# Two small VectorE working buffers, the search's `low` and the first router logits product, moved from SBUF into spare columns of the miscellaneous PSUM tensor

A Trainium2 kernel in raw Bass, reviewed for correctness before it was run.

## The reference

~~~python
import numpy as np
import jax
import jax.numpy as jnp
def _softmax(x, axis=-1):
    return jax.nn.softmax(x, axis=axis)
def _gelu(x):
    return jax.nn.gelu(x, approximate=True)
def _silu(x):
    return jax.nn.silu(x)
def _sigmoid(x):
    return jax.nn.sigmoid(x)
def _layernorm(x, axis=-1, eps=1e-05):
    m = jnp.mean(x, axis=axis, keepdims=True)
    v = jnp.var(x, axis=axis, keepdims=True)
    return (x - m) / jnp.sqrt(v + eps)
def _scatter_add(tgt, idx, src, axis=0):
    return tgt.at[idx].add(src)
def _segment_sum(src, seg, n):
    return jax.ops.segment_sum(src, seg, n)
kernel_name = 'mk_xattn_ffn_d1_seqx_r4_51acaf'
def setup_inputs(seed: int=0):
    np.random.seed(seed)
    _w = jnp.asarray
    def _rec_inputs():
        import jax
        import jax.numpy as jnp
        _rk = jax.random.key(seed)
        x = -0.0002928 + 1 * jax.random.normal(jax.random.fold_in(_rk, 1), (8, 512, 256), jnp.float32)
        _lenS = 512 - jax.random.randint(jax.random.fold_in(_rk, 7), (8,), 0, max(1, 512 // 4) + 1, jnp.int32)
        _lenS2 = 64 - jax.random.randint(jax.random.fold_in(_rk, 8), (8,), 0, max(1, 64 // 4) + 1, jnp.int32)
        _ctx_1024P = jax.random.normal(jax.random.fold_in(_rk, 11), (8, 16, 256), jnp.float32)
        _ctx_1024c = jax.random.dirichlet(jax.random.fold_in(_rk, 511), 0.3 * jnp.ones((16,), jnp.float32), (8, 64))
        _ctx_1024t = jnp.einsum('bsk,bkd->bsd', _ctx_1024c, _ctx_1024P)
        _ctx_1024t = _ctx_1024t * jax.lax.rsqrt(jnp.mean(jnp.square(_ctx_1024t)) + 1e-12) * 0.953939
        ctx_1024 = -1.39393e-06 + 0.999914 * (_ctx_1024t + 0.3 * jax.random.normal(jax.random.fold_in(_rk, 611), (8, 64, 256), jnp.float32))
        _validS = jnp.arange(512)[None, :] < _lenS[:, None]
        _validS2 = jnp.arange(64)[None, :] < _lenS2[:, None]
        _causal = jnp.tril(jnp.ones((512, 512), dtype=bool))
        mask_BxSxS2_ff1 = jnp.where(jnp.ones((8, 512, 64), dtype=bool), 1.0, 0.0).astype(jnp.float32)
        return (x, ctx_1024, mask_BxSxS2_ff1)
    x, ctx_1024, mask_BxSxS2_ff1 = _rec_inputs()
    def _L0_xattn_setup():
        import jax, jax.numpy as jnp
        import numpy as np
        B, S, D, H = (2, 512, 256, 16)
        DK = D // H
        key = jax.random.key(seed)
        ks = jax.random.split(key, 12)
        sc = 1.0 / np.sqrt(D)
        return {'target': jax.random.normal(ks[0], (B, S, D), jnp.float32), 'source': jax.random.normal(ks[1], (B, S, D), jnp.float32), 'memory': jax.random.normal(ks[2], (B, S, D), jnp.float32), 'mask': jnp.ones((B, S, S), jnp.float32), 'WQ': jax.random.normal(ks[3], (D, D), jnp.float32) * sc, 'bQ': jnp.zeros((D,), jnp.float32), 'WK': jax.random.normal(ks[4], (D, D), jnp.float32) * sc, 'bK': jnp.zeros((D,), jnp.float32), 'WV': jax.random.normal(ks[5], (D, D), jnp.float32) * sc, 'bV': jnp.zeros((D,), jnp.float32), 'Wp': jax.random.normal(ks[6], (D, D), jnp.float32) * sc, 'bp': jnp.zeros((D,), jnp.float32)}
    _L0_xattn_all = _L0_xattn_setup()
    _L0_xattn_in = {k: v for k, v in _L0_xattn_all.items() if k in ('WQ', 'bQ', 'WK', 'bK', 'WV', 'bV', 'Wp', 'bp')}
    del _L0_xattn_all
    def _L0_ffn_setup():
        import jax, jax.numpy as jnp
        import numpy as np
        NUM_EXPERTS = 8
        HIDDEN = 256
        D_FF = 1024
        SCALE = 0.8
        SPARSITY = 0.1
        def _perturb_attractive(w, scale=SCALE, sparsity=SPARSITY):
            a = jnp.abs(w)
            flat = a.ravel()
            n = flat.shape[0]
            k = max(1, int(n * sparsity / 2))
            s = jnp.sort(flat)
            thr_bot = s[k - 1]
            thr_top = s[n - k]
            tier = jnp.where(a >= thr_top, -1.0, jnp.where(a <= thr_bot, 1.0, 0.0))
            return w + scale * w * tier
        def _stack_expert_params(w):
            pw = _perturb_attractive(w)
            return jnp.concatenate([w[None], jnp.broadcast_to(pw, (NUM_EXPERTS - 1,) + w.shape)], axis=0)
        key = jax.random.key(seed)
        ks = jax.random.split(key, 6)
        B, S, H, F, E = (2, 512, HIDDEN, D_FF, NUM_EXPERTS)
        return {'x': jax.random.normal(ks[0], (B, S, H), dtype=jnp.float32), 'W1': jax.random.normal(ks[1], (H, F), dtype=jnp.float32) * (1.0 / np.sqrt(H)), 'b1': jax.random.normal(ks[2], (F,), dtype=jnp.float32) * 0.02, 'W2': jax.random.normal(ks[3], (F, H), dtype=jnp.float32) * (1.0 / np.sqrt(F)), 'b2': jax.random.normal(ks[4], (H,), dtype=jnp.float32) * 0.02, 'ln_gamma': jnp.ones((H,), dtype=jnp.float32), 'ln_beta': jnp.zeros((H,), dtype=jnp.float32), 'Wr': jax.random.normal(ks[5], (H, E), dtype=jnp.float32) * (1.0 / np.sqrt(H)), 'br': jnp.zeros((E,), dtype=jnp.float32)}
    _L0_ffn_all = _L0_ffn_setup()
    _L0_ffn_in = {k: v for k, v in _L0_ffn_all.items() if k in ('W1', 'b1', 'W2', 'b2', 'ln_gamma', 'ln_beta', 'Wr', 'br')}
    del _L0_ffn_all
    return {'x': x, 'ctx_1024': ctx_1024, 'mask_BxSxS2_ff1': mask_BxSxS2_ff1, 'L0_xattn_WQ': _L0_xattn_in['WQ'], 'L0_xattn_bQ': _L0_xattn_in['bQ'], 'L0_xattn_WK': _L0_xattn_in['WK'], 'L0_xattn_bK': _L0_xattn_in['bK'], 'L0_xattn_WV': _L0_xattn_in['WV'], 'L0_xattn_bV': _L0_xattn_in['bV'], 'L0_xattn_Wp': _L0_xattn_in['Wp'], 'L0_xattn_bp': _L0_xattn_in['bp'], 'L0_ffn_W1': _L0_ffn_in['W1'], 'L0_ffn_b1': _L0_ffn_in['b1'], 'L0_ffn_W2': _L0_ffn_in['W2'], 'L0_ffn_b2': _L0_ffn_in['b2'], 'L0_ffn_ln_gamma': _L0_ffn_in['ln_gamma'], 'L0_ffn_ln_beta': _L0_ffn_in['ln_beta'], 'L0_ffn_Wr': _L0_ffn_in['Wr'], 'L0_ffn_br': _L0_ffn_in['br']}
def reference(x, ctx_1024, mask_BxSxS2_ff1, L0_xattn_WQ, L0_xattn_bQ, L0_xattn_WK, L0_xattn_bK, L0_xattn_WV, L0_xattn_bV, L0_xattn_Wp, L0_xattn_bp, L0_ffn_W1, L0_ffn_b1, L0_ffn_W2, L0_ffn_b2, L0_ffn_ln_gamma, L0_ffn_ln_beta, L0_ffn_Wr, L0_ffn_br):
    import jax
    import jax.numpy as jnp
    def _L0_xattn_ref(target, source, memory, mask, WQ, bQ, WK, bK, WV, bV, Wp, bp):
        import jax, jax.numpy as jnp
        import numpy as np
        B, S, D, H = (2, 512, 256, 16)
        DK = D // H
        b = target.shape[0]
        Q = (target @ WQ + bQ).reshape(b, H, -1, DK)
        K = (source @ WK + bK).reshape(b, H, -1, DK)
        V = (memory @ WV + bV).reshape(b, H, -1, DK)
        scale = jnp.asarray(K.shape[-1], jnp.float32) ** 0.5
        QK_T = jnp.einsum('bhqd,bhkd->bhqk', Q, K)
        QK_T = QK_T * mask[:, None, :, :]
        attn = jax.nn.softmax(QK_T, axis=-1) / scale
        out = jnp.einsum('bhqk,bhkd->bhqd', attn, V)
        out = out.transpose(0, 2, 1, 3).reshape(b, -1, D)
        return out @ Wp + bp
    def _L0_ffn_ref(x, W1, b1, W2, b2, ln_gamma, ln_beta, Wr, br):
        import jax, jax.numpy as jnp
        import numpy as np
        NUM_EXPERTS = 8
        HIDDEN = 256
        D_FF = 1024
        SCALE = 0.8
        SPARSITY = 0.1
        def _perturb_attractive(w, scale=SCALE, sparsity=SPARSITY):
            a = jnp.abs(w)
            flat = a.ravel()
            n = flat.shape[0]
            k = max(1, int(n * sparsity / 2))
            s = jnp.sort(flat)
            thr_bot = s[k - 1]
            thr_top = s[n - k]
            tier = jnp.where(a >= thr_top, -1.0, jnp.where(a <= thr_bot, 1.0, 0.0))
            return w + scale * w * tier
        def _stack_expert_params(w):
            pw = _perturb_attractive(w)
            return jnp.concatenate([w[None], jnp.broadcast_to(pw, (NUM_EXPERTS - 1,) + w.shape)], axis=0)
        mu = jnp.mean(x, axis=-1, keepdims=True)
        var = jnp.mean(jnp.square(x - mu), axis=-1, keepdims=True)
        h = (x - mu) * jax.lax.rsqrt(var + 1e-05) * ln_gamma + ln_beta
        logits = jnp.einsum('bsh,he->bse', h, Wr) + br
        probs = jax.nn.softmax(logits, axis=-1)
        W1s = _stack_expert_params(W1)
        b1s = _stack_expert_params(b1)
        W2s = _stack_expert_params(W2)
        b2s = _stack_expert_params(b2)
        pre = jnp.einsum('bsh,ehf->besf', x, W1s) + b1s[None, :, None, :]
        act = jax.nn.gelu(pre)
        y = jnp.einsum('besf,efh->besh', act, W2s) + b2s[None, :, None, :]
        out = jnp.einsum('bse,besh->bsh', probs, y)
        return out
    x = x + _L0_xattn_ref(_layernorm(x, axis=-1), ctx_1024, ctx_1024, mask_BxSxS2_ff1, L0_xattn_WQ, L0_xattn_bQ, L0_xattn_WK, L0_xattn_bK, L0_xattn_WV, L0_xattn_bV, L0_xattn_Wp, L0_xattn_bp)
    x = x + _L0_ffn_ref(_layernorm(x, axis=-1), L0_ffn_W1, L0_ffn_b1, L0_ffn_W2, L0_ffn_b2, L0_ffn_ln_gamma, L0_ffn_ln_beta, L0_ffn_Wr, L0_ffn_br)
    return x
_drawn_inputs = setup_inputs
def setup_inputs(seed=0):
    import zlib
    import numpy as np
    out = dict(_drawn_inputs(seed))
    spreads = {'L0_xattn_bQ': (0.0, 0.1),
     'L0_xattn_bK': (0.0, 0.1),
     'L0_xattn_bV': (0.0, 0.442),
     'L0_xattn_bp': (0.0, 0.1),
     'L0_ffn_ln_gamma': (1.0, 0.6),
     'L0_ffn_ln_beta': (0.0, 0.8),
     'L0_ffn_br': (0.0, 0.8)}
    factors = {'L0_ffn_b1': 6.481, 'L0_ffn_b2': 3.768}
    for name, (base, spread) in spreads.items():
        noise = np.random.default_rng([zlib.crc32(name.encode()), seed]).standard_normal(out[name].shape)
        drawn = base * np.exp(spread * noise) if base else spread * noise
        out[name] = jnp.asarray(drawn.astype(out[name].dtype))
    for name, factor in factors.items():
        out[name] = (out[name] * factor).astype(out[name].dtype)
    return out
~~~

## The kernel before

This version passed the check below.

Parts that the change does not touch are left out, as marked.

~~~python
from contextlib import ExitStack
import concourse.bass as bass
from concourse import mybir
ALU = mybir.AluOpType
ACT = mybir.ActivationFunctionType
AX = mybir.AxisListType
F32 = mybir.dt.float32
F32R = mybir.dt.float32r
BF16 = mybir.dt.bfloat16
U16 = mybir.dt.uint16
U32 = mybir.dt.uint32
P = 128
EPS = 1e-5
SPARSITY = 0.1
SCALE = 0.8
BITS = (15, 16)
AHEAD = 3
class Signal:
    def __init__(self, handle, per):
        self.handle, self.per = handle, per
    def at(self, batch, count=None):
        return (batch + 1) * self.per + (self.per if count is None else count)
def build_program(nc, x, ctx_in, mask, WQ, bQ, WK, bK, WV, bV, Wp, bp,
                  W1, b1, W2, b2, gamma, beta, Wr, br, out):
    B, S, D = x.shape
    CT = ctx_in.shape[1]
    F = W1.shape[1]
    E = Wr.shape[1]
    H = 16
    DK = D // H
    NT = S // P
    DC = D // P
    FC = F // P
    HH = H // 2
    R = S // H
    C = S // R
    CC = C // NT
    G = H // 2
    VW = 2 * DK + 2
    KC = B * CT // P
# ... lines 41 to 44 left out
    SEARCH_N = [D * F, D * F, D * F, D * F, F, F, D, D]
    RANKS = [rank(n, s % 2 == 0) for s, n in enumerate(SEARCH_N)]
    NS = len(RANKS)
    WN = D * F // P
    ctx = ExitStack()
    def sb(name, shape, dt=F32):
        return ctx.enter_context(nc.sbuf_tensor(name, shape, dt))
    def sig(name, per=1):
        s = Signal(ctx.enter_context(nc.semaphore(name)), per)
        signals.append(s)
        return s
    def sem(name):
        return ctx.enter_context(nc.semaphore(name))
    signals = []
    ps_s, ps_l, ps_y, ps_m = (ctx.enter_context(nc.psum_tensor(f"ps_{n}", [P, 2, 512], F32)) for n in "slym")
    q_scr = nc.dram_tensor("q_scr", [2, B, H, DK, C, R], F32, kind="Internal").ap()
    v_scr = nc.dram_tensor("v_scr", [B, CT, D], F32, kind="Internal").ap()
    k_scr = nc.dram_tensor("k_scr", [B, CT, D], F32, kind="Internal").ap()
    kh_scr = nc.dram_tensor("kh_scr", [B, P, 2 * DC * CT], F32, kind="Internal").ap()
    xt_scr = nc.dram_tensor("xt_scr", [B, P, DC * S], F32, kind="Internal").ap()
    acc_scr = nc.dram_tensor("acc_scr", [B, P, NT * (D + 1)], F32, kind="Internal").ap()
    def view(region, start, *shape):
        n = 1
        for d in shape:
            n *= d
        ap = region[:, start:start + n]
        if len(shape) == 1:
            return ap
        names = "abc"[:len(shape)]
        return ap.rearrange("p (" + " ".join(names) + ") -> p " + " ".join(names), **dict(zip(names[1:], shape[1:])))
    region_a = sb("region_a", [P, 6 * H * CT])
    region_b = sb("region_b", [P, 2 * WN])
    region_c = [sb(f"region_c_{n}", [P, 4 * S], F32R) for n in ("hi", "lo")]
    region_d = [sb(f"region_d_{n}", [P, DC * S], F32R) for n in ("hi", "lo")]
    stage = view(region_a, 0, 4 * DC * D)
    ctxt = view(region_a, 4 * DC * D, KC, D)
    kv = view(region_a, 4 * DC * D + KC * D, 2, KC, D)
    kk = view(region_a, 4 * DC * D + 3 * KC * D, KC, D)
    sc = view(region_a, 0, NT, H * CT)
    pT = view(region_a, 4 * H * CT, 2, G * P)
    wraw = view(region_b, 0, 2, WN)
    x2T = view(region_b, 0, DC, S)
    g = view(region_b, DC * S, 4, S)
    keep = view(region_b, DC * S + 4 * S, NT, D)
    wagain = view(region_a, 0, 2, WN)
    tier = view(region_a, 2 * WN, WN)
    cT = [view(r, 0, DC, B * CT) for r in region_c]
    kT = [view(r, DC * B * CT, DC, B * CT) for r in region_c]
    gs = [view(r, 0, 4, S) for r in region_c]
    wkv = [view(r, 0, 2, DC, D) for r in region_d]
    oT = [view(r, 0, DC, S) for r in region_d]
    ident = sb("ident", [P, P])
    ones = sb("ones", [P, P])
    ones_bf = sb("ones_bf", [P, 2], BF16)
    mhalf = sb("mhalf", [P, NT])
    epsb = sb("epsb", [P, NT])
    wqp = [sb(f"wqp_{n}", [P, 2, DC, D], F32R) for n in ("hi", "lo")]
    bq = sb("bq", [P, DC])
    rows = sb("rows", [P, 3, D])
    bkb, bvb, bpb = (rows[:, n, :] for n in range(3))
    w1s = [sb(f"w1_{n}", [P, DC * F], F32R) for n in ("hi", "lo")]
    w2s = [sb(f"w2_{n}", [P, FC * D], F32R) for n in ("hi", "lo")]
    bias = sb("bias", [P, 2, FC + DC])
    b2row = sb("b2row", [P, 2, D])
    gam = sb("gam", [P, DC])
    bet = sb("bet", [P, DC])
    wr = sb("wr", [P, DC, E])
    gw = sb("gw", [P, DC, E])
    bw = sb("bw", [P, DC, E])
    brb = sb("brb", [P, E])
    rc = sb("rc", [P, E])
    key = sb("key", [P, 4, WN], U16)
    skey = sb("skey", [P, 4, FC], U16)
    ind = [sb(f"ind{n}", [P, WN], BF16) for n in range(4)]
    sind = sb("sind", [P, 4, FC])
    sabs = sb("sabs", [P, FC + DC])
    ranks = sb("ranks", [P, NS])
    prefix = sb("prefix", [P, NS])
    cand = sb("cand", [P, NS])
    low = sb("low", [P, NS])
    half = sb("half", [P, 2])
    below = sb("below", [P, NS])
    cnt = sb("cnt", [P, NS])
    fail = sb("fail", [P, NS])
    fcnt = sb("fcnt", [P, NS])
    smark = sb("smark", [P, 4, FC], U16)
    thr = sb("thr", [P, NS, 2], U16)
    xa = sb("xa", [P, NT, D])
    x2 = sb("x2", [P, NT, D])
    mk = sb("mk", [P, NT, CT])
    stat = sb("stat", [P, NT, 6])
    mv = [sb(f"mv{n}", [P, NT, 2]) for n in range(2)]
    var = [sb(f"var{n}", [P, NT]) for n in range(2)]
    rstd = [sb(f"rstd{n}", [P, NT]) for n in range(2)]
    nmean = [sb(f"nmean{n}", [P, NT]) for n in range(2)]
    shiftby = [sb(f"shiftby{n}", [P, NT]) for n in range(2)]
    rvar = sb("rvar", [P, NT])
    rrstd = sb("rrstd", [P, NT])
    carry = sb("carry", [P, 1])
    tick = sb("tick", [P, 1])
    xh = [xa, sb("xh1", [P, NT, D])]
    xhT = [sb(f"xhT_{n}", [P, DC, S], F32R) for n in ("hi", "lo")]
    qn = [sb(f"qn_{n}", [P, DC, S], F32R) for n in ("hi", "lo")]
    qs = [sb(f"qs_{n}", [P, DC, S], F32R) for n in ("hi", "lo")]
    kbd = sb("kbd", [P, 2, DC, HH, CT], F32R)
    vbd = sb("vbd", [P, G, VW])
    mx = sb("mx", [P, NT, H])
    rs = sb("rs", [P, 2, H])
    on = sb("on", [P, NT, D])
    x2s = [sb(f"x2s_{n}", [P, DC, S], F32R) for n in ("hi", "lo")]
    lg = sb("lg", [P, NT, E])
    lt = sb("lt", [P, NT, E])
    lmx = sb("lmx", [P, NT])
    s8 = sb("s8", [P, NT])
    s7 = sb("s7", [P, NT])
    p0 = sb("p0", [P, NT])
    acc = sb("acc", [P, NT, D + 1])
    ld_w4 = [sem(f"ld_w{n}") for n in "qkvp"]
    ld_bq = sem("ld_bq")
    ld_route = sem("ld_route")
    ld_row = [sem(f"ld_row_{n}") for n in ("bk", "bv", "bp")]
    ld_ctx = sem("ld_ctx")
    ld_w = [sem(f"ld_w{n}") for n in "12"]
    ld_b = sem("ld_b12")
    ld_b2row = sem("ld_b2row")
    ld_again = [sem(f"ld_again_{n}") for n in range(2)]
    consts_ready = sem("consts_ready")
    eye_ready = sem("eye_ready")
    proj_hi = [sem(f"proj_hi_{n}") for n in "qkvp"]
    proj_lo = [sem(f"proj_lo_{n}") for n in "qkvp"]
    ctx_turned = sem("ctx_turned")
    ctx_hi = sem("ctx_hi")
    ctx_lo = sem("ctx_lo")
    kv_product = sem("kv_product")
    kv_biased = sem("kv_biased")
    kv_out = sem("kv_out")
    kk_in = sem("kk_in")
    k0_lo_in = sem("k0_lo_in")
    k_turned = sem("k_turned")
    k_hi = sem("k_hi")
    k_lo = sem("k_lo")
    kh_out = sem("kh_out")
    w_hi = sem("w_hi")
    w_lo = sem("w_lo")
    route_w = sem("route_w")
    route_sum = sem("route_sum")
    route_ready = sem("route_ready")
    key_ready = sem("key_ready")
    state_ready = sem("state_ready")
    key_mark = sem("key_mark")
    thr_ready = sem("thr_ready")
    tier_step = sem("tier_step")
    pw_ready = sem("pw_ready")
    pw_hi = sem("pw_hi")
    pw_lo = sem("pw_lo")
# ... lines 200 to 206 left out
    below_step = sig("below_step")
    cand_step = sig("cand_step")
    low_step = sig("low_step")
    half_step = sig("half_step")
    x_in = sig("x_in", 16)
# ... lines 212 to 247 left out
    r_rstd = sig("r_rstd")
    r_step = sig("r_step", 4)
    r_exp = sig("r_exp")
    r_sum = sig("r_sum", 3)
# ... lines 252 to 265 left out
    def three(eng, out_ap, a, b, first=True, last=True):
        eng.matmul(out_ap, a[0], b[0], start=first, stop=False)
        eng.matmul(out_ap, a[0], b[1], start=False, stop=False)
        return eng.matmul(out_ap, a[1], b[0], start=False, stop=last)
    def wait(eng, signal, batch, count=None):
        value = signal.at(batch, count)
        if not (isinstance(value, int) and value <= 0):
# ... lines 273 to 278 left out
    TURN = (BITS[0] - AHEAD) // 4
# ... lines 280 to 294 left out
    def _(sp):
# ... lines 296 to 335 left out
        def load_row(n, v):
            sp.dma_start(rows[:, n, :], v.rearrange("(a d) -> a d", a=1).to_broadcast([P, D])).then_inc(ld_row[n], 16)
        with nc.allow_non_contiguous_dma(reason="small vectors laid out by partition"):
            sp.dma_start(ctxt[:], ctx_in.rearrange("b t d -> (b t) d").rearrange("(k p) d -> p k d", p=P)).then_inc(ld_ctx, 16)
# ... lines 340 to 352 left out
            load_w(3, Wp)
            sp.dma_start(b2row[:, 0, :], b2.rearrange("(a d) -> a d", a=1).to_broadcast([P, D])).then_inc(ld_b2row, 16)
            sp.dma_start(gam[:], gamma.rearrange("(c p) -> p c", p=P)).then_inc(ld_route, 16)
            sp.dma_start(bet[:], beta.rearrange("(c p) -> p c", p=P)).then_inc(ld_route, 16)
            sp.dma_start(wr[:], Wr.rearrange("(c p) e -> p c e", p=P)).then_inc(ld_route, 16)
            sp.dma_start(brb[:], br.rearrange("(a e) -> a e", a=1).to_broadcast([P, E])).then_inc(ld_route, 16)
        sp.wait_ge(kv_biased, KC)
        sp.dma_start(k_scr.rearrange("b t d -> (b t) d").rearrange("(k p) d -> p k d", p=P), kv[:, 0]).then_inc(kv_out, 16)
# ... lines 361 to 434 left out
    def _(pe):
# ... lines 436 to 480 left out
        def values(b, j):
            wait(pe, pT_ready, b, j + 1)
            if j == 0:
                wait(pe, v_in, b)
                wait(pe, r_step, b - 1, 1)
            else:
                wait(pe, o_norm, b, j)
            for n in range(G):
                mm = pe.matmul(ps_m[:, 0, n * VW:(n + 1) * VW], pT[:, j % 2, n * P:(n + 1) * P], vbd[:, n, :],
                               start=True, stop=True)
            mm.then_inc(o_product.handle, 1)
# ... lines 492 to 516 left out
        def router(b, t):
            if t == 0:
                wait(pe, x2T_ready, b)
            for c in range(DC):
                mm = pe.matmul(ps_m[:, 0, t * E:(t + 1) * E], x2T[:, c, t * P:(t + 1) * P], gw[:, c, :],
                               start=c == 0, stop=c == DC - 1)
            if t == NT - 1:
# ... lines 524 to 548 left out
        def count(k, s):
            wait(pe, below_step, k - 1)
            wait(pe, ind_ready, k, s + 1)
            for c in range(WN // P):
                mm = pe.matmul(ps_m[:, 1, s:s + 1], ind[s][:, c * P:(c + 1) * P], ones_bf[:, 0:1],
                               start=c == 0, stop=c == WN // P - 1)
            mm.then_inc(ind_counted.handle, 1)
        def total(k):
            wait(pe, cnt_ready, k)
            pe.matmul(ps_m[:, 1, NS:2 * NS], ones[:], cnt[:], start=True, stop=True).then_inc(total_ready.handle, 1)
        def keys_values(n, dst):
            pe.wait_ge(proj_lo[n + 1], 1)
# ... lines 561 to 568 left out
        for c in range(DC):
            for k in range(KC):
                mm = pe.transpose(ps_m[:, c, k * P:(k + 1) * P], ctxt[:, k, c * P:(c + 1) * P], ident[:])
        mm.then_inc(ctx_turned, 1)
        pe.wait_ge(ctx_lo, 1)
# ... lines 574 to 603 left out
        for c in range(DC):
            mm = pe.matmul(ps_m[:, 0, 0:E], ones[:], bw[:, c, :], start=c == 0, stop=c == DC - 1)
        mm.then_inc(route_sum, 1)
        for s in range(4):
# ... lines 608 to 708 left out
    def _(act):
# ... lines 710 to 735 left out
        def router_exp(b):
            wait(act, r_step, b)
            act.activation(lt[:], lg[:], ACT.Exp).then_inc(r_exp.handle, 1)
        def gelu(e, b, f):
            s = ex[e]
# ... lines 741 to 751 left out
        act.wait_ge(ctx_turned, 1)
        act.activation(cT[0], ps_m[:], ACT.Copy).then_inc(ctx_hi, 1)
        high_queries_input(0)
        act.wait_ge(ld_w[0], 16)
# ... lines 756 to 809 left out
    def _(pool):
# ... lines 811 to 819 left out
        pool.wait_ge(eye_ready, 2)
        root = float(DK) ** 0.5
        pool.memset(vbd[0:CT, :, 2 * DK:2 * DK + 1], root).then_inc(eye_ready, 1)
        pool.wait_ge(eye_ready, 3)
# ... lines 824 to 826 left out
        def rsqrt(n, b):
# ... lines 828 to 830 left out
            wait(pool, s["rstd"], b)
            pool.tensor_tensor(shiftby[n][:], nmean[n][:], rstd[n][:], ALU.mult).then_inc(s["shift"].handle, 1)
        def normalise(n, b, src, *tiles):
            s = ln[n]
            if 0 in tiles:
                wait(pool, s["shift"], b)
                wait(pool, xT_turned if n == 0 else x2_turned, b - 1)
                pool.tensor_tensor(tick[:], mhalf[:, 0:1], mhalf[:, 0:1], ALU.add)
            for t in tiles:
                pool.tensor_scalar(xh[n][:, t, :], src[:, t, :], rstd[n][:, t:t + 1], shiftby[n][:, t:t + 1],
                                   ALU.mult, ALU.add).then_inc(s["xhat"].handle, 1)
        def shift(b, j):
            wait(pool, s_max, b, j + 1)
            m = sc[:, j, :].rearrange("p (h k) -> p h k", k=CT)
            pool.tensor_tensor(m, m, mx[:, j, :].unsqueeze(2).to_broadcast([P, H, CT]), ALU.subtract).then_inc(s_shifted.handle, 1)
        def router_rsqrt(b):
            wait(pool, r_step, b - 1, 1)
            pool.tensor_tensor(rvar[:], rstd[1][:], rstd[1][:], ALU.mult).then_inc(r_var.handle, 1)
            wait(pool, r_var, b, 1)
            pool.tensor_tensor(rvar[:], rvar[:], mv[1][:, :, 1], ALU.mult).then_inc(r_var.handle, 1)
            wait(pool, r_var, b, 2)
            pool.tensor_tensor(rvar[:], rvar[:], epsb[:], ALU.add).then_inc(r_var.handle, 1)
            wait(pool, r_var, b)
            pool.tensor_tensor(rrstd[:], rvar[:], mhalf[:], ALU.pow).then_inc(r_rstd.handle, 1)
        def bias_residual(b):
            wait(pool, xr_in, b)
            for t in range(NT):
                i = pool.tensor_tensor(x2[:, t, :], x2[:, t, :], bpb, ALU.add)
            i.then_inc(xr_biased.handle, 1)
        def low_part(e, b, f):
            s = ex[e]
            wait(pool, s["g_hi"], b, f + 1)
            wait(pool, s["y_step"], b if f >= 4 else b - 1, f - 3 if f >= 4 else f + 5)
            pool.tensor_tensor(gs[1][:, f % 4, :], g[:, f % 4, :], gs[0][:, f % 4, :].bitcast(F32), ALU.subtract).then_inc(s["g_lo"].handle, 1)
        rsqrt(0, 0)
        normalise(0, 0, xa, 0, 1, 2, 3)
        for n, ws in enumerate((w1s, w2s)):
            pool.wait_ge(w_hi, n + 1)
            pool.tensor_tensor(ws[1][:], wraw[:, n, :], ws[0][:].bitcast(F32), ALU.subtract).then_inc(w_lo, 1)
        shift(0, 0)
        shift(0, 1)
# ... lines 872 to 874 left out
        def body(i, rnd, first=False, last=False, turn=False):
            more = not isinstance(i, int) or i + 2 < B
            def low(f):
                if not first:
                    low_part(0, i - 1, f)
            shift(i, 2)
            shift(i, 3)
            bias_residual(i)
            low(0)
            if more:
                rsqrt(0, i + 2)
            low(1)
            if more:
                normalise(0, i + 2, xa, 0)
            low(2)
            low(3)
            low(4)
            low(5)
            if more:
                normalise(0, i + 2, xa, 1)
# ... lines 895 to 899 left out
            if more:
                normalise(0, i + 2, xa, 2)
            low(6)
            low(7)
            if more:
                normalise(0, i + 2, xa, 3)
# ... lines 906 to 910 left out
        pipeline(pool, body, last_expert)
    @block.vector
    def _(dve):
        def split(dst, src, hi_signal, hi_value, lo_signal):
            dve.tensor_copy(dst[0], src).then_inc(hi_signal, 1)
            dve.wait_ge(hi_signal, hi_value)
            dve.tensor_tensor(dst[1], src, dst[0].bitcast(F32), ALU.subtract).then_inc(lo_signal, 1)
        def stats(n, b, src):
            s = ln[n]
            for t in range(NT):
                dve.bn_stats(stat[:, t, :], src[:, t, :]).then_inc(s["stats"].handle, 1)
            wait(dve, s["stats"], b)
            dve.memset(carry[:], 0.0)
            for t in range(NT):
                dve.bn_aggr(mv[n][:, t, :], stat[:, t, :]).then_inc(s["mean"].handle, 1)
            wait(dve, s["mean"], b)
            dve.tensor_scalar(var[n][:], mv[n][:, :, 1], EPS, None, ALU.add).then_inc(s["var"].handle, 1)
            dve.tensor_scalar(nmean[n][:], mv[n][:, :, 0], -1.0, None, ALU.mult).then_inc(s["var"].handle, 1)
        def low_queries_input(b):
            wait(dve, xT_hi, b)
            dve.tensor_tensor(xhT[1][:], ps_s[:], xhT[0][:].bitcast(F32), ALU.subtract).then_inc(xT_lo.handle, 1)
        def low_queries(b):
            for m in range(DC):
                wait(dve, q_hi, b, m + 1)
                dve.scalar_tensor_tensor(qn[1][:, m, :], ps_s[:, m, :], bq[:, m:m + 1], qn[0][:, m, :].bitcast(F32),
                                         ALU.add, ALU.subtract).then_inc(q_lo.handle, 1)
        def low_x2(b):
            wait(dve, ex[0]["x2_hi"], b)
            dve.tensor_tensor(x2s[1][:], x2T, x2s[0][:].bitcast(F32), ALU.subtract).then_inc(ex[0]["x2_lo"].handle, 1)
        def mask_scores(b, j, n):
            m = sc[:, j, :].rearrange("p (h k) -> p h k", k=CT)
            if j == 0 and n == 0:
                wait(dve, mask_in, b)
            wait(dve, p_turned, b - 1, j + 1)
            wait(dve, s_product, b, DC * j + n + 1)
            dve.tensor_tensor(m[:, n * HH:(n + 1) * HH], ps_s[:, n, :].rearrange("p (h k) -> p h k", k=CT),
                              mk[:, j, :].unsqueeze(1).to_broadcast([P, HH, CT]), ALU.mult).then_inc(s_masked.handle, 1)
        def top_scores(b, j):
            wait(dve, s_masked, b, DC * (j + 1))
            dve.tensor_reduce(mx[:, j, :], sc[:, j, :].rearrange("p (h k) -> p h k", k=CT), AX.X, ALU.max).then_inc(s_max.handle, 1)
        def normalise_output(b, j):
            o = ps_m[:, 0, 0:G * VW].rearrange("p (g v) -> p g v", v=VW)
            wait(dve, o_product, b, j + 1)
            dve.reciprocal(rs[:, j % 2, :].rearrange("p (g o) -> p g o", o=2), o[:, :, 2 * DK:VW]).then_inc(o_recip.handle, 1)
            wait(dve, o_recip, b, j + 1)
            if j == 0:
                wait(dve, o_turned, b - 1)
            for a in range(2):
                i = dve.tensor_tensor(
                    on[:, j, :].rearrange("p (g v) -> p g v", v=2 * DK)[:, :, a * DK:(a + 1) * DK],
                    o[:, :, a * DK:(a + 1) * DK],
                    rs[:, j % 2, :].rearrange("p (g o) -> p g o", o=2)[:, :, a:a + 1].to_broadcast([P, G, DK]), ALU.mult)
            i.then_inc(o_norm.handle, 1)
        def low_output(b):
            wait(dve, oT_hi, b)
            dve.tensor_tensor(oT[1], ps_s[:], oT[0].bitcast(F32), ALU.subtract).then_inc(oT_lo.handle, 1)
        def add_residual(b):
            wait(dve, xr_biased, b)
            for n in range(2):
                wait(dve, a_product, b, n + 1)
                half_x2 = x2[:, 2 * n:2 * n + 2, :].rearrange("p t d -> p (t d)")
                dve.tensor_tensor(half_x2, ps_s[:, n, :], half_x2, ALU.add).then_inc(x2_ready.handle, 1)
            wait(dve, x2_ready, b)
        def split_x2(b):
            wait(dve, xt_in, b)
            if isinstance(b, int) and b == 0:
                wait(dve, ex[0]["h_product"], B - 1)
            else:
                wait(dve, ex[1]["h_product"], b - 1)
            split([t[:] for t in x2s], x2T, ex[1]["x2_hi"].handle, ex[1]["x2_hi"].at(b), ex[1]["x2_lo"].handle)
        def over(ap):
            return ap.unsqueeze(2).to_broadcast([P, NT, E])
        def logits(b):
            wait(dve, r_product, b)
            wait(dve, r_rstd, b)
            dve.tensor_tensor(lg[:], ps_m[:, 0, 0:NT * E].rearrange("p (t e) -> p t e", e=E), over(rrstd[:]), ALU.mult).then_inc(r_step.handle, 1)
            wait(dve, r_step, b, 1)
            dve.tensor_tensor(lg[:], lg[:], rc[:].unsqueeze(1).to_broadcast([P, NT, E]), ALU.add).then_inc(r_step.handle, 1)
            wait(dve, r_step, b, 2)
            dve.tensor_reduce(lmx[:], lg[:], AX.X, ALU.max).then_inc(r_step.handle, 1)
            wait(dve, r_step, b, 3)
            dve.tensor_tensor(lg[:], lg[:], over(lmx[:]), ALU.subtract).then_inc(r_step.handle, 1)
        def probabilities(b):
            wait(dve, r_exp, b)
            dve.tensor_reduce(s8[:], lt[:], AX.X, ALU.add).then_inc(r_sum.handle, 1)
            dve.tensor_reduce(s7[:], lt[:, :, 1:E], AX.X, ALU.add).then_inc(r_sum.handle, 1)
            wait(dve, r_sum, b, 2)
            dve.reciprocal(s8[:], s8[:]).then_inc(r_sum.handle, 1)
            wait(dve, r_sum, b)
            wait(dve, ex[0]["acc_io"], b - 1)
            dve.tensor_tensor(p0[:], lt[:, :, 0], s8[:], ALU.mult).then_inc(r_probs.handle, 1)
            dve.tensor_tensor(acc[:, :, D], s7[:], s8[:], ALU.mult).then_inc(r_probs.handle, 1)
        def base(e, b):
            s = ex[e]
            if e == 0:
                wait(dve, r_probs, b)
                wait(dve, keep_in, b)
            else:
                wait(dve, s["acc_io"], b)
            for t in range(NT):
                weight = p0[:, t:t + 1] if e == 0 else acc[:, t, D:D + 1]
                onto = keep[:, t, :] if e == 0 else acc[:, t, 0:D]
                dve.scalar_tensor_tensor(onto, b2row[:, e, :], weight, onto, ALU.mult, ALU.add).then_inc(s["based"].handle, 1)
        def mix(e, b):
            s = ex[e]
            wait(dve, s["y_step"], b)
            wait(dve, s["based"], b)
            for t in range(NT):
                weight = p0[:, t:t + 1] if e == 0 else acc[:, t, D:D + 1]
                onto = keep[:, t, :] if e == 0 else acc[:, t, 0:D]
                dve.scalar_tensor_tensor(acc[:, t, 0:D], ps_y[:, t // 2, (t % 2) * D:(t % 2) * D + D], weight, onto,
                                         ALU.mult, ALU.add).then_inc(s["mixed"].handle, 1)
        def halfword(ap, upper):
            return ap.bitcast(U16).rearrange("p (n two) -> p n two", two=2)[:, :, upper]
        small = [(slice(0, FC), slice(0, FC)), (slice(0, FC), slice(0, FC)),
                 (slice(0, DC), slice(FC, FC + DC)), (slice(0, DC), slice(FC, FC + DC))]
        key_of = [[0, 0, 1, 1], [0, 2, 1, 3]]
        def compare(k, rnd, s):
            wait(dve, cand_step, k - 1)
            wait(dve, ind_counted, k - 1, s + 1)
            dve.tensor_scalar(ind[s][:], key[:, key_of[rnd][s], :], cand[:, s:s + 1], None, ALU.is_le).then_inc(ind_ready.handle, 1)
        def compare_small(k):
            dve.tensor_tensor(sind[:], skey[:], cand[:, 4:NS].unsqueeze(2).to_broadcast([P, 4, FC]), ALU.is_le).then_inc(sind_ready.handle, 1)
        def compares(k, rnd):
            for s in range(4):
                compare(k, rnd, s)
            compare_small(k)
        def counts(k):
            wait(dve, total_ready, k - 1)
            wait(dve, sind_ready, k)
            dve.tensor_reduce(cnt[:, 4:NS], sind[:], AX.X, ALU.add).then_inc(cnt_ready.handle, 1)
            wait(dve, ind_counted, k)
            dve.tensor_copy(cnt[:, 0:4], ps_m[:, 1, 0:4]).then_inc(cnt_ready.handle, 1)
        def decide(k):
            wait(dve, total_ready, k)
            totals = ps_m[:, 1, NS:2 * NS]
            dve.tensor_tensor(fail[:], totals, ranks[:], ALU.is_lt).then_inc(failed.handle, 1)
            wait(dve, failed, k)
            wait(dve, low_step, k - 1)
            wait(dve, half_step, k - 1)
            dve.scalar_tensor_tensor(cand[:], fail[:], half[:, 0:1], low[:], ALU.mult, ALU.add).then_inc(cand_step.handle, 1)
            dve.tensor_tensor(fcnt[:], totals, fail[:], ALU.mult).then_inc(below_step.handle, 1)
            wait(dve, cand_step, k)
            dve.tensor_scalar(low[:], cand[:], half[:, 1:2], None, ALU.subtract).then_inc(low_step.handle, 1)
            wait(dve, below_step, k)
            dve.tensor_tensor(below[:], below[:], fcnt[:], ALU.max)
            wait(dve, low_step, k)
            dve.tensor_scalar(half[:], half[:], 0.5, None, ALU.mult).then_inc(half_step.handle, 1)
        def start_round(bits):
            dve.memset(below[:], 0.0).then_inc(state_ready, 1)
            dve.memset(cand[:], float(2 ** (bits - 1) - 1)).then_inc(state_ready, 1)
            dve.memset(low[:], float(2 ** (bits - 2) - 1)).then_inc(state_ready, 1)
            dve.memset(half[:, 0:1], float(2 ** (bits - 1))).then_inc(state_ready, 1)
            dve.memset(half[:, 1:2], float(2 ** (bits - 3))).then_inc(state_ready, 1)
        def take_prefix():
            dve.tensor_scalar(prefix[:], cand[:], 0.5, None, ALU.add).then_inc(state_ready, 1)
        def second_round():
            wait(dve, cand_step, BITS[0] - 1)
            wait(dve, half_step, BITS[0] - 1)
            wait(dve, ind_counted, BITS[0] - 1)
            take_prefix()
            dve.wait_ge(state_ready, NS + 6)
            marks = 1
            for n in range(2):
                dve.wait_ge(key_ready, 8 + 2 * n)
                for s in range(2):
                    dve.tensor_scalar(ind[s][:].bitcast(U16), key[:, n, :], prefix[:, 2 * n + s:2 * n + s + 1], 65535.0,
                                      ALU.not_equal, ALU.mult).then_inc(key_mark, 1)
                marks += 2
                dve.wait_ge(key_mark, marks)
                dve.tensor_tensor(key[:, n, :], ind[0][:].bitcast(U16), key[:, 2 + n, :], ALU.max).then_inc(key_ready, 1)
                dve.tensor_tensor(key[:, 2 + n, :], ind[1][:].bitcast(U16), key[:, 2 + n, :], ALU.max).then_inc(key_ready, 1)
            for s, (sk, v) in enumerate(small):
                mark = smark[:, s, sk]
                dve.tensor_scalar(mark, skey[:, s, sk], prefix[:, 4 + s:5 + s], 65535.0, ALU.not_equal, ALU.mult).then_inc(key_mark, 1)
                marks += 1
                dve.wait_ge(key_mark, marks)
                dve.tensor_tensor(skey[:, s, sk], mark, halfword(bias[:, 0, v], 0), ALU.max).then_inc(key_ready, 1)
            dve.tensor_copy(thr[:, :, 1], prefix[:]).then_inc(thr_ready, 1)
            dve.tensor_tensor(ranks[:], ranks[:], below[:], ALU.subtract).then_inc(state_ready, 1)
            dve.wait_ge(thr_ready, 1)
            dve.wait_ge(state_ready, NS + 7)
            start_round(BITS[1])
            dve.wait_ge(state_ready, NS + 12)
            dve.wait_ge(key_ready, 16)
        def split_projection(n, dst):
            dve.wait_ge(ld_w4[n], 16)
            src = stage[:, n * DC * D:(n + 1) * DC * D].rearrange("p (c d) -> p c d", d=D)
            if n == 0:
                src = src.rearrange("p c (h d) -> p c d h", d=DK)
                dst = [w.rearrange("p c (d h) -> p c d h", d=DK) for w in dst]
            for c in range(DC):
                dve.tensor_copy(dst[0][:, c], src[:, c]).then_inc(proj_hi[n], 1)
            dve.wait_ge(proj_hi[n], DC)
            for c in range(DC):
                i = dve.tensor_tensor(dst[1][:, c], src[:, c], dst[0][:, c].bitcast(F32), ALU.subtract)
            i.then_inc(proj_lo[n], 1)
        def bias_context(n, src, row):
            dve.wait_ge(ld_row[n], 16)
            for k in range(KC):
                dve.wait_ge(kv_product, n * KC + 2 * (k // 2) + 2)
                dve.tensor_tensor(kv[:, n, k, :], src[:, k // 2, (k % 2) * D:(k % 2) * D + D], row, ALU.add).then_inc(kv_biased, 1)
        def keys_of(n):
            dve.wait_ge(ld_w[n], 16)
            dve.tensor_scalar(key[:, n, :], halfword(wraw[:, n, :], 1), 0x7FFF, None, ALU.bitwise_and).then_inc(key_ready, 1)
        dve.memset(skey[:], 65535.0).then_inc(key_mark, 1)
        split_projection(1, [w[:, 0] for w in wkv])
        dve.wait_ge(ctx_hi, 1)
        dve.tensor_tensor(cT[1], ps_m[:], cT[0].bitcast(F32), ALU.subtract).then_inc(ctx_lo, 1)
        wait(dve, x_in, 0)
        stats(0, 0, xa)
        split_projection(0, [w[:, 0] for w in wqp])
        bias_context(0, ps_l, bkb)
        split_projection(2, [w[:, 1] for w in wkv])
        low_queries_input(0)
        split_projection(3, [w[:, 1] for w in wqp])
        low_queries(0)
        bias_context(1, ps_y, bvb)
        keys_of(0)
        keys_of(1)
        dve.wait_ge(ld_b, 32)
        dve.wait_ge(key_mark, 1)
        for s, (sk, v) in enumerate(small):
            dve.tensor_scalar(skey[:, s, sk], halfword(bias[:, 0, v], 1), 0x7FFF, None, ALU.bitwise_and).then_inc(key_ready, 1)
        for s, r in enumerate(RANKS):
            dve.memset(ranks[:, s:s + 1], float(r)).then_inc(state_ready, 1)
        start_round(BITS[0])
        dve.wait_ge(state_ready, NS + 5)
        dve.wait_ge(key_ready, 6)
        compares(0, 0)
        dve.wait_ge(k_hi, 1)
        dve.tensor_tensor(kT[1], ps_l[:], kT[0].bitcast(F32), ALU.subtract).then_inc(k_lo, 1)
        counts(0)
        dve.wait_ge(ld_route, 64)
        for c in range(DC):
            dve.tensor_scalar(bw[:, c, :], wr[:, c, :], bet[:, c:c + 1], None, ALU.mult).then_inc(route_w, 1)
            dve.tensor_scalar(gw[:, c, :], wr[:, c, :], gam[:, c:c + 1], None, ALU.mult).then_inc(route_w, 1)
        mask_scores(0, 0, 0)
        mask_scores(0, 0, 1)
# ... lines 1150 to 1164 left out
        dve.wait_ge(route_sum, 1)
        dve.tensor_tensor(rc[:], ps_m[:, 0, 0:E], brb[:], ALU.add).then_inc(route_ready, 1)
        counts(2)
        wait(dve, x_in, 1)
# ... lines 1169 to 1249 left out
        def perturb(dst, w, mag, tr, s, done):
            limit = thr[:].rearrange("p s two -> p (s two)").bitcast(F32)
            def done_then(ins):
                steps[0] += 1
                ins.then_inc(tier_step, 1)
                dve.wait_ge(tier_step, steps[0])
            done_then(dve.tensor_scalar(mag.bitcast(U32), w.bitcast(U32), 0x7FFFFFFF, None, ALU.bitwise_and))
            done_then(dve.tensor_scalar(tr, mag, limit[:, s:s + 1], -2.0, ALU.is_ge, ALU.mult))
            done_then(dve.scalar_tensor_tensor(tr, mag, limit[:, s + 1:s + 2], tr, ALU.is_le, ALU.add))
            done_then(dve.tensor_scalar(tr, tr, -1.0, SCALE, ALU.max, ALU.mult))
            dve.scalar_tensor_tensor(dst, tr, 1.0, w, ALU.add, ALU.mult).then_inc(done, 1)
        def last_expert():
            wait(dve, cand_step, sum(BITS) - 1)
            take_prefix()
            dve.wait_ge(state_ready, NS + 13)
            dve.tensor_copy(thr[:, :, 0], prefix[:]).then_inc(thr_ready, 1)
            dve.wait_ge(thr_ready, 2)
# ... lines 1267 to 1287 left out
        def perturbed_expert(b, first=False):
# ... lines 1289 to 1292 left out
            for f in range(FC):
                wait(dve, s["g_hi"], b, f + 1)
                wait(dve, s["y_step"], b if f >= 4 else b - 1, f - 3 if f >= 4 else f + 5)
                dve.tensor_tensor(gs[1][:, f % 4, :], g[:, f % 4, :], gs[0][:, f % 4, :].bitcast(F32), ALU.subtract).then_inc(s["g_lo"].handle, 1)
            base(1, b)
        perturbed_expert(0, first=True)
# ... lines 1299 to 1302 left out
_INS = ["x", "ctx_1024", "mask_BxSxS2_ff1", "L0_xattn_WQ", "L0_xattn_bQ", "L0_xattn_WK", "L0_xattn_bK",
        "L0_xattn_WV", "L0_xattn_bV", "L0_xattn_Wp", "L0_xattn_bp", "L0_ffn_W1", "L0_ffn_b1", "L0_ffn_W2",
        "L0_ffn_b2", "L0_ffn_ln_gamma", "L0_ffn_ln_beta", "L0_ffn_Wr", "L0_ffn_br"]
def kernel(**inputs):
# ... lines 1307 to 1311 left out
    for name in _INS:
        a = np.ascontiguousarray(inputs[name])
        arrays["in_" + name] = a
        args.append(nc.dram_tensor("in_" + name, a.shape, mybir.dt.from_np(a.dtype), kind="ExternalInput").ap())
    args.append(nc.dram_tensor("out_x", inputs["x"].shape, F32, kind="ExternalOutput").ap())
# ... lines 1317 to 1319 left out
~~~

## The change

The change uses columns of `ps_m` that no matmul addresses after the context transposes. The threshold search's `low` goes next to the counts and totals in bank 1. The first router product goes to `lgr` at the tail of bank 0, and the bias add then brings it back to `lg` in SBUF. The arithmetic, the semaphores and the step counts stay as they were.

~~~diff
--- before.py
+++ after.py
@@ -120,9 +120,10 @@
     sabs = sb("sabs", [P, FC + DC])
     ranks = sb("ranks", [P, NS])
     prefix = sb("prefix", [P, NS])
     cand = sb("cand", [P, NS])
-    low = sb("low", [P, NS])
+    low = ps_m[:, 1, 2 * NS:3 * NS]
+    lgr = ps_m[:, 0, 512 - NT * E:512].rearrange("p (t e) -> p t e", e=E)
     half = sb("half", [P, 2])
     below = sb("below", [P, NS])
     cnt = sb("cnt", [P, NS])
     fail = sb("fail", [P, NS])
@@ -982,11 +983,11 @@
             return ap.unsqueeze(2).to_broadcast([P, NT, E])
         def logits(b):
             wait(dve, r_product, b)
             wait(dve, r_rstd, b)
-            dve.tensor_tensor(lg[:], ps_m[:, 0, 0:NT * E].rearrange("p (t e) -> p t e", e=E), over(rrstd[:]), ALU.mult).then_inc(r_step.handle, 1)
+            dve.tensor_tensor(lgr, ps_m[:, 0, 0:NT * E].rearrange("p (t e) -> p t e", e=E), over(rrstd[:]), ALU.mult).then_inc(r_step.handle, 1)
             wait(dve, r_step, b, 1)
-            dve.tensor_tensor(lg[:], lg[:], rc[:].unsqueeze(1).to_broadcast([P, NT, E]), ALU.add).then_inc(r_step.handle, 1)
+            dve.tensor_tensor(lg[:], lgr, rc[:].unsqueeze(1).to_broadcast([P, NT, E]), ALU.add).then_inc(r_step.handle, 1)
             wait(dve, r_step, b, 2)
             dve.tensor_reduce(lmx[:], lg[:], AX.X, ALU.max).then_inc(r_step.handle, 1)
             wait(dve, r_step, b, 3)
             dve.tensor_tensor(lg[:], lg[:], over(lmx[:]), ALU.subtract).then_inc(r_step.handle, 1)
@@ -1047,20 +1048,20 @@
             dve.tensor_tensor(fail[:], totals, ranks[:], ALU.is_lt).then_inc(failed.handle, 1)
             wait(dve, failed, k)
             wait(dve, low_step, k - 1)
             wait(dve, half_step, k - 1)
-            dve.scalar_tensor_tensor(cand[:], fail[:], half[:, 0:1], low[:], ALU.mult, ALU.add).then_inc(cand_step.handle, 1)
+            dve.scalar_tensor_tensor(cand[:], fail[:], half[:, 0:1], low, ALU.mult, ALU.add).then_inc(cand_step.handle, 1)
             dve.tensor_tensor(fcnt[:], totals, fail[:], ALU.mult).then_inc(below_step.handle, 1)
             wait(dve, cand_step, k)
-            dve.tensor_scalar(low[:], cand[:], half[:, 1:2], None, ALU.subtract).then_inc(low_step.handle, 1)
+            dve.tensor_scalar(low, cand[:], half[:, 1:2], None, ALU.subtract).then_inc(low_step.handle, 1)
             wait(dve, below_step, k)
             dve.tensor_tensor(below[:], below[:], fcnt[:], ALU.max)
             wait(dve, low_step, k)
             dve.tensor_scalar(half[:], half[:], 0.5, None, ALU.mult).then_inc(half_step.handle, 1)
         def start_round(bits):
             dve.memset(below[:], 0.0).then_inc(state_ready, 1)
             dve.memset(cand[:], float(2 ** (bits - 1) - 1)).then_inc(state_ready, 1)
-            dve.memset(low[:], float(2 ** (bits - 2) - 1)).then_inc(state_ready, 1)
+            dve.memset(low, float(2 ** (bits - 2) - 1)).then_inc(state_ready, 1)
             dve.memset(half[:, 0:1], float(2 ** (bits - 1))).then_inc(state_ready, 1)
             dve.memset(half[:, 1:2], float(2 ** (bits - 3))).then_inc(state_ready, 1)
         def take_prefix():
             dve.tensor_scalar(prefix[:], cand[:], 0.5, None, ALU.add).then_inc(state_ready, 1)
~~~

## The check

The check is the build for the chip, then a run in the instruction-level simulator with its race detector on. The run must end, and the outputs must be finite and agree with the reference within bounds. The ways it can end:

A. it passes
B. a data race: two accesses to the same memory (SBUF, PSUM or DRAM) that nothing orders, a PSUM bank conflict among them
C. a semaphore race: a wait that different increments can meet, or an increment or clear that is not ordered with a wait and can change what the wait sees
D. deadlock or hang: instructions wait on each other for ever, whether the build finds the cycle, the simulator stops, or the run times out
E. NaN or inf turns up in an output or on the way
F. wrong values: finite, but they differ from the reference by more than the check allows
G. a read of memory that was never written or still holds another tile's data, or an access out of bounds
H. the build refuses the kernel: no space, an operand or instruction that the hardware rules do not allow, or a check of the builder such as low-precision accumulation
I. the chip stops the program with an error

## The review, before the run

**Layout.** `ps_m` is `[P, 2, 512]` fp32, so each middle index is one 2 KiB bank. With NS = 8, NT = 4, E = 8, G = 8 and VW = 34, bank 1 holds counts in 0:4, totals in 8:16 and `low` in 16:24. Bank 0 holds attention values in 0:272, router products in 0:32 and `lgr` in 480:512. `low` and `lgr` share no bytes with the others listed. A matmul with `start=True` clears written-bits, not data, so `low` keeps its value across `count` and `total`.

**Operand rules.** Every changed instruction has at most one PSUM tensor input:
- `lgr` is made from `ps_m` and `rrstd`.
- `lg` is made from `lgr` and `rc`.
- `cand` is made from `fail` and `low`.

All PSUM writes are fp32. A VectorE memset into PSUM is legal.

**`low` in bank 1.** The other party is PE, through `count` and `total`.
- `decide(k)` starts with `wait(dve, total_ready, k)`, so PE has finished step k in this bank.
- PE's next access is `count(k+1, s)`, behind `wait(pe, ind_ready, k + 1, s + 1)`. That increment comes from `compare(k+1)`, which follows `decide(k)` on VectorE, including its `wait(dve, low_step, k)`. The read and the write of `low` are both finished by then.
- The memset in round one follows the context read of `ps_m[:]`. ACT's read is covered by `ctx_hi`. VectorE's own read is covered by `ctx_lo`, then PE, then `kv_product`.
- The memset in round two follows `cand_step`, `half_step` and `ind_counted` of step 14, and PE cannot reach step 15 before `ind_ready`.
- `state_ready` totals are unchanged: NS+5, +6, +7, +12, +13.

Bank 1 is closed as far as the visible code shows.

**`lgr` in bank 0.** Before the change, the first instruction of `logits` was VectorE's last access to this bank for a batch. It raised `r_step` to 1 of 4, and PE takes the bank back on exactly that count: `wait(pe, r_step, b - 1, 1)` in `values(b, 0)`.

Now the second instruction also reads bank 0, at columns 480:512 on all partitions. It finishes only at `r_step` 2. The wait in `values` still asks for 1. When count 1 of batch b-1 arrives, two accesses are released together:
- VectorE's `tensor_tensor(lg[:], lgr, ...)`, a read of bank 0;
- PE's first matmuls into `ps_m[:, 0, n * VW:(n + 1) * VW]`, a write of bank 0.

The columns are disjoint, so no value changes. The Trainium skill's PSUM page says two engines on one bank and quadrant collide even at disjoint columns, and that the guard must be by bank.

**Could another edge order them?** `values(b, 0)` also waits on `pT_ready`, which goes back through ACT, Pool and VectorE's `top_scores(b, 0)`. If VectorE issues `logits(b-1)` before those scores, the read is ordered. The same holds if ACT runs `router_exp(b-1)` before it produces that `pT`. A further possible path is a `low_x2(b-1)` issued after the logits and needed by an earlier PE matmul.

The bodies that fix these orders are not shown. Pool's prologue computes `shift(0, 0)` and `shift(0, 1)` ahead of the body, and the body starts with `shift(i, 2)`. Scores 0 and 1 of the next batch are therefore probably masked in the previous body, perhaps before the router result arrives. The explicit `r_step` wait suggests that the author did not rely on another edge.

**Other uses.**
- Pool's `wait(pool, r_step, b - 1, 1)` protects `rrstd`, still read only by the first instruction: safe.
- `lgr` reuse across batches is covered by the later `r_step` waits on VectorE.
- `lg` is now first written at step 2, after ACT's earlier read, which `r_exp` orders: safe.
- Increment counts are unchanged, so no new deadlock.
- Numerics are the same fp32 operations.

**Least trusted place:** the handover of bank 0 from `logits(b-1)` to `values(b, 0)`.

A 0.31, B 0.62, C 0.01, D 0.01, E 0.01, F 0.02, G 0.01, H 0.01, I 0.00

Forecast: B

## The result

The version failed with a data race.

~~~text
PsumBankConflict: PSUM bank conflict (core 0): PE WRITE(ps_m) and the earlier DVE READ(ps_m) both use PSUM bank 6, partitions 0-31, and nothing orders them: the earlier instruction is DVE instruction #230 and engine PE is only synchronized with DVE instructions through #229. Two engines may not access one 2048-byte PSUM bank within the same 32-partition quadrant at the same time, reads included and whether or not their bytes overlap (here partitions 0-127 on DVE and 0-127 on PE): the bank is one single-ported RAM per partition and the hardware does not arbitrate. On trn2 the NEFF runs to completion and NRT reports TRAINIUM_NC_ERROR_TYPE_PSUM_COLLISION (NRT_EXEC_COMPLETED_WITH_ERR, code 1004), a colliding read can return corrupted data and a colliding Activation or DVE write is mostly dropped; measured for every pairing of a PE write, an Activation read or write and a DVE read or write in one block, clean across quadrants and across banks. Order the two with a semaphore wait, or put them on different banks. (neuron-cc's scheduler fences such pairs, in a pass concourse does not run; Tile serializes the accesses to each PSUM bank.)
Prior Instruction I-7253 : DVE TensorTensor wait:S[r_step]>=5 out=[dt.float32@lg_set:[[32, 128], [1, 32]]] in=[dt.float32@ps_m_set+480:[[1024, 128], [1, 32]], dt.float32@rc_set:[[8, 128], [0, 4], [1, 8]]] op=AluOpType.add  update:S[r_step]++1
Current Instruction I-1734 :  PE Matmult wait:S[r_step]>=R[PE_tmp_1731] out=[dt.float32@ps_m_set:[[1024, 128], [1, 34]]] in=[dt.float32@vbd_set:[[272, 128], [1, 34]], dt.float32@region_a_set+4096:[[6144, 128], [1, 128]]] start_tensor_calc=True stop_tensor_calc=True tile_size=(128, 128) tile_position=(0, 0) 
~~~

## The repair

A later version passed the same check. Against the failing version:

~~~diff
--- before.py
+++ after.py
@@ -477,19 +477,19 @@
             else:
                 wait(pe, pT_ready, b, j)
             for n in range(G):
                 mm = pe.transpose(ps_s[:, n // 4, (n % 4) * P:(n % 4 + 1) * P], sc[:, j, n * P:(n + 1) * P], ident[:])
             mm.then_inc(p_turned.handle, 1)
         def values(b, j):
             wait(pe, pT_ready, b, j + 1)
             if j == 0:
                 wait(pe, v_in, b)
-                wait(pe, r_step, b - 1, 1)
+                wait(pe, r_step, b - 1, 2)
             else:
                 wait(pe, o_norm, b, j)
             for n in range(G):
                 mm = pe.matmul(ps_m[:, 0, n * VW:(n + 1) * VW], pT[:, j % 2, n * P:(n + 1) * P], vbd[:, n, :],
                                start=True, stop=True)
             mm.then_inc(o_product.handle, 1)
         def turn_output(b):
             wait(pe, o_norm, b)
             wait(pe, pT_ready, b)
~~~

## Why

**The fault.** The change makes the second instruction of `logits` read PSUM, but leaves in place a release count that was set for the first instruction.

Before the change, the first `tensor_tensor` read the router products from `ps_m[:, 0, 0:NT * E]` and wrote `lg[:]` in SBUF. Everything after it in `logits` worked on SBUF. Its increment of `r_step` was therefore the moment at which VectorE was done with that bank for the batch. PE used exactly that count in `values`: `wait(pe, r_step, b - 1, 1)`.

After the change the intermediate is `lgr = ps_m[:, 0, 512 - NT * E:512]`, columns 480:512 of the same bank. The second instruction, `dve.tensor_tensor(lg[:], lgr, rc[:]...)`, reads it. VectorE now leaves the bank at count 2, while PE is still let in at count 1.

**How the message comes about.**
- `r_step` has `per` 4, so `at(0, 1)` is (0 + 1) · 4 + 1 = 5. The DVE instruction waits `S[r_step]>=5`, reads `ps_m_set+480` and `rc_set`, and writes `lg_set`. It is the second instruction of `logits` for batch 0.
- The PE instruction writes 34 columns at the start of `ps_m`, from `vbd_set` and `region_a_set+4096`. VW is 34, and `pT` starts at 4 · 16 · 64 = 4096, so with its `r_step` wait, which `values` has only for `j == 0`, this is the `n == 0` matmul of `values` with `j == 0`.
- Its `r_step` wait uses a register. With batch 1 the code makes that value `at(0, 1)`, again 5.
- One increment to 5 thus releases both. PE is "only synchronized with DVE instructions through #229", and the read is #230. This fits #229 being the first product, though the message does not name #229.
- "PSUM bank 6" fits the allocation order: `ps_s`, `ps_l`, `ps_y` and `ps_m` take two banks each, so `ps_m[:, 0]` would be the seventh.

The columns 0:34 and 480:512 do not overlap. The bank and the partitions do, and that is what must be ordered.

**The repair.** One line changes: `wait(pe, r_step, b - 1, 1)` becomes `wait(pe, r_step, b - 1, 2)`. Count 2 comes from the instruction that reads `lgr`. The remaining instructions of `logits` touch only `lg` and `lmx`, so at count 2 VectorE has left the bank. This is a cure: the wait now follows the last read on the instruction that performs it.

It adds no cycle. The second instruction's own wait is for count 1, which the first instruction raises, and it needs nothing from the next batch's `values`. The later version passed the check, which confirms it.

**Lines that have nothing to do with it.** Moving `low` to `ps_m[:, 1, 2 * NS:3 * NS]` stayed in the passing version, as did its use in `decide` and `start_round`. Pool's `wait(pool, r_step, b - 1, 1)` in `router_rsqrt` rightly stays at 1. It guards `rrstd`, which in the printed code only the first instruction of `logits` reads.

**Not settled.** The tool stops at the first conflict, so the failing run does not show whether later batches would collide too. The lines that fix the order of the pipeline bodies are left out. The message alone shows that no other chain of waits covered this pair.

## On a chip

Yes, it can do harm: the Trainium skill's PSUM page reports that a PE write overlapping a VectorE read of one bank and quadrant raises the collision error with status 1004, disjoint columns included, and that the colliding read mostly gets wrong data. Here that could corrupt `lg` and with it the routing weights. Whether the two would overlap in time in this kernel on a chip was not run.

## The review in hindsight

The review named the fault and its letter. The step that decided it was to ask what `r_step` count 1 had meant before the change, "VectorE's last access to this bank for a batch". It then noted that the second instruction "finishes only at `r_step` 2" while "The wait in `values` still asks for 1". The tool reported exactly that pair.

It also looked for another edge that could order the two and left this open, since the bodies that fix the order are among the lines left out. That explains the 0.31 kept for A. The run shows that PE knew VectorE only through #229.

There is one small flaw. "The columns are disjoint, so no value changes" holds for the bytes addressed, but not for the chip. There a colliding read can return wrong data even at disjoint columns, as the PSUM page says.

## What to carry to other kernels

When a temporary moves from SBUF into spare columns of a PSUM bank, every instruction that touches it becomes a user of that bank. List the other engines' waits that release the bank, and check that at each handover at least one count covers the last instruction that now touches the bank. Check the other direction too: that each such instruction comes after the other engines' earlier accesses, and that a raised count closes no cycle. Disjoint columns prove nothing, because two engines must be ordered by bank and 32-partition quadrant. A wait on the same semaphore that guards something else, as Pool's wait guards `rrstd` here, need not be raised for the bank's sake; check that the move did not change the last use of what it guards.
